# A change to a kernel

A Trainium2 kernel in Tile for eight cores. Each change is traced through the code before it is run; then its result is given, and at the end why.

## The inputs

From the reference program:

~~~python
kernel_name = 'mk_adj_resnorm_d2_adj_128_db3c4a'
def setup_float32(seed: int = 0):
    np.random.seed(seed)
    _w = jnp.asarray
    def _rec_inputs():
        import jax
        import jax.numpy as jnp
        _gk = jax.random.key(0)
        x = -0.003407 + 1.001 * jax.random.normal(jax.random.fold_in(_gk, 1), (2708, 128), jnp.float32)
        _a = jax.random.bernoulli(jax.random.fold_in(_gk, 2), 0.0014771, (2708, 2708))
        _a = jnp.logical_or(_a, jnp.swapaxes(_a, -1, -2))
        _a = jnp.logical_or(_a, jnp.eye(2708, dtype=bool))
        _af = _a.astype(jnp.float32)
        _af = _af * jax.random.uniform(jax.random.fold_in(_gk, 3), (2708, 2708), jnp.float32, 0.05, 5.06092)
        adj = _af
        return x, adj
    x, adj = _rec_inputs()
    def _L0_gnn_setup():
        import jax, jax.numpy as jnp
        import numpy as np
        N = 1024
        D = 128
        H = 8
        key = jax.random.key(0)
        ks = jax.random.split(key, 7)
        s = (D * H) ** (-0.5)
        return {'x': jax.random.normal(ks[0], (N, D), dtype=jnp.float32), 'spatial_encoding': jax.random.normal(ks[1], (N, N), dtype=jnp.float32), 'edge_encoding': jax.random.normal(ks[2], (N, N), dtype=jnp.float32), 'Wq': jax.random.normal(ks[3], (D * H, D), dtype=jnp.float32) * s, 'Wk': jax.random.normal(ks[4], (D * H, D), dtype=jnp.float32) * s, 'Wv': jax.random.normal(ks[5], (D * H, D), dtype=jnp.float32) * s, 'Wo': jax.random.normal(ks[6], (D, D * H), dtype=jnp.float32) * s}
    _L0_gnn_all = _L0_gnn_setup()
    _L0_gnn_in = {k: v for k, v in _L0_gnn_all.items() if k in ('Wq', 'Wk', 'Wv', 'Wo', )}
    del _L0_gnn_all
    def _L1_gnn_setup():
        import jax, jax.numpy as jnp
        import numpy as np
        N = 16384
        DIM_IN = 128
        DIM_OUT = 128
        HIDDEN = (DIM_IN + DIM_OUT) // 2
        def gcn(x, adj, W, b):
            return adj @ (x @ W) + b
        key = jax.random.key(0)
        ks = jax.random.split(key, 8)
        s_in = 1.0 / np.sqrt(DIM_IN)
        s_h = 1.0 / np.sqrt(HIDDEN)
        return {'x': jax.random.normal(ks[0], (N, DIM_IN), dtype=jnp.float32), 'adj': jax.random.uniform(ks[1], (N, N), dtype=jnp.float32) * (1.0 / N), 'W2': jax.random.uniform(ks[2], (DIM_IN, HIDDEN), minval=-s_in, maxval=s_in, dtype=jnp.float32), 'b2': jnp.zeros((HIDDEN,), dtype=jnp.float32), 'W4': jax.random.uniform(ks[3], (HIDDEN, DIM_OUT), minval=-s_h, maxval=s_h, dtype=jnp.float32), 'b4': jnp.zeros((DIM_OUT,), dtype=jnp.float32), 'res_w': jax.random.uniform(ks[4], (DIM_OUT, HIDDEN), minval=-s_h, maxval=s_h, dtype=jnp.float32), 'res_b': jax.random.uniform(ks[5], (DIM_OUT,), minval=-s_h, maxval=s_h, dtype=jnp.float32)}
    _L1_gnn_all = _L1_gnn_setup()
    _L1_gnn_in = {k: v for k, v in _L1_gnn_all.items() if k in ('W2', 'b2', 'W4', 'b4', 'res_w', 'res_b', )}
    del _L1_gnn_all
    return {
        "x": x,
        "adj": adj,
        "L0_gnn_Wq": _L0_gnn_in["Wq"],
        "L0_gnn_Wk": _L0_gnn_in["Wk"],
        "L0_gnn_Wv": _L0_gnn_in["Wv"],
        "L0_gnn_Wo": _L0_gnn_in["Wo"],
        "L1_gnn_W2": _L1_gnn_in["W2"],
        "L1_gnn_b2": _L1_gnn_in["b2"],
        "L1_gnn_W4": _L1_gnn_in["W4"],
        "L1_gnn_b4": _L1_gnn_in["b4"],
        "L1_gnn_res_w": _L1_gnn_in["res_w"],
        "L1_gnn_res_b": _L1_gnn_in["res_b"],
    }
def setup_inputs():
    return {k: jnp.asarray(v).astype(jnp.bfloat16) for k, v in setup_float32(0).items()}
~~~

## The kernel

This version passes the check below.

~~~python
import contextlib
import math
import concourse.bass as bass
import concourse.tile as tile
from concourse import mybir
from concourse.masks import make_identity
from concourse.kernels.custom_comms.mesh import tile_mesh_allgather_device
F32 = mybir.dt.float32
I32 = mybir.dt.int32
BF16 = mybir.dt.bfloat16
ACT = mybir.ActivationFunctionType
ALU = mybir.AluOpType
GROUPS = [list(range(8))]
N = 2708
D = 128
HD = 8
NH = 16
MT = 118
NT = 23
NB = 22
BW = 124
NCOL = NB * BW
ACOL = NCOL + 8
NDV = 4 * BW
NAC = NCOL - NDV
ROWS = 339
SLOT = NH * N
QL = 352 * 128
SR = 352
EPS = 1e-5
SHIFT = -40.0
DVSH = -1.25
C3 = -0.10644614
R2, R1, R0 = -4.62983328, -2.01651622, 3.60291525
FSCALE = math.exp(127.0 * math.log(2.0) - 90.0) * C3
ITILES = [(0, 128), (128, 128), (256, 83)]
def input_shard_spec():
    return {"x": (("core_a", "core_b"), None)}
def mrows(t):
    return MT if t < N - NT * (MT - 1) else MT - 1
def kernel(tc, ins, outs):
    nc = tc.nc
    with contextlib.ExitStack() as es:
        Kernel(tc, ins, outs, es).build()
class Kernel:
    def __init__(self, tc, ins, outs, es):
        self.tc, self.nc, self.ins, self.out, self.es = tc, tc.nc, ins, outs[0], es
    def build(self):
        self.alloc()
        self.loads()
        self.prologue()
        self.attention()
        self.tail()
    def dram(self, name, shape):
        return self.nc.dram_tensor(name, shape, BF16)
    def alloc(self):
        nc, tc, es = self.nc, self.tc, self.es
        self.pid = nc.partition_id()
        self.par = self.pid % 2
        self.q_d = {k: self.dram(k + "t_d", [8, QL]) for k in "qkv"}
        self.ao_d = self.dram("ao_d", [(64 + ROWS * 128 + 64) * 8])
        self.bx_d = self.dram("bx_d", [1024])
        self.bg_d = self.dram("bg_d", [10, 1024])
        self.px_d = self.dram("px_d", [64 + ROWS * 128 + 64])
        self.py_d = self.dram("py_d", [64 + ROWS * 128 + 64])
        self.gx_d = self.dram("gx_d", [8 * SR * 128])
        self.gy_d = self.dram("gy_d", [N * 128])
        self.y2_d = self.dram("y2_d", [SR, 128])
        self.g2_d = self.dram("g2_d", [8 * SR, 128])
        self.z_d = self.dram("z_d", [SR, 128])
        self.g3_d = self.dram("g3_d", [8 * SR, 128])
        big = self.big = es.enter_context(tc.sbuf_pool(name="big", bufs=1))
        self.psc = es.enter_context(tc.psum_pool(name="psc", bufs=2))
        self.psd = es.enter_context(tc.psum_pool(name="psd", bufs=1))
        self.A = big.tile([128, NT, ACOL], BF16, name="A")
        self.W = [big.tile([128, NT, 128], BF16, name=f"W{i}") for i in range(2)]
        self.P = [big.tile([128, NCOL + 4], BF16, name=f"P{i}") for i in range(2)]
        self.V = big.tile([128, NT, NH, HD + 1], BF16, name="V")
        self.QP = big.tile([128, NCOL], BF16, name="QP")
        self.KP = big.tile([128, NT * MT], BF16, name="KP")
        self.ident = big.tile([128, 128], BF16, name="ident")
        self.ident2 = big.tile([128, 128], BF16, name="ident2")
        self.xr = big.tile([128, 3, 128], BF16, name="xr")
        self.WoT = big.tile([128, 8, 128], BF16, name="WoT")
        self.W2 = big.tile([128, 128], BF16, name="W2")
        self.W4 = big.tile([128, 128], BF16, name="W4")
        self.rWT = big.tile([128, 128], BF16, name="rWT")
        self.b2f = big.tile([128, 1], F32, name="b2f")
        self.bb = big.tile([128, 128], F32, name="bb")
        self.epsb = big.tile([128, 1], F32, name="epsb")
    def sc(self):
        return self.psc.tile([128, 1536], F32, name="sc")
    def b1(self, k):
        return self.psd.tile([128, 512], F32, name=("dv", "pv")[k % 2])
    def loads(self):
        nc, ins = self.nc, self.ins
        st = self.st = contextlib.ExitStack()
        self.stg = st.enter_context(self.tc.sbuf_pool(name="stg", bufs=3))
        self.st1 = st.enter_context(self.tc.sbuf_pool(name="st1", bufs=1))
        self.wl = {}
        nc.vector.memset(self.xr[64:128, 2, :], 0.0)
        for nm in "qkv":
            self.wl[nm] = self.st1.tile([128, 8, 128], BF16, name="l" + nm)
        self.wol = self.st1.tile([128, 8, 128], BF16, name="wol")
        self.rW = self.st1.tile([128, 128], BF16, name="rW")
        nc.scalar.dma_start(out=self.wl["q"][:], in_=ins["L0_gnn_Wq"].rearrange("(j h) d -> j h d", h=8))
        x, par = ins["x"], self.par
        for it, r0, nr in ((0, 0, 128), (1, 0, 128), (2, 0, 80), (2, 80, 3)):
            i0 = ITILES[it][0]
            nc.gpsimd.dma_start(out=self.xr[r0:r0 + nr, it, :], in_=x[bass.ds(par * 338 + i0 + r0, nr), :])
        nc.scalar.dma_start(out=self.wl["k"][:], in_=ins["L0_gnn_Wk"].rearrange("(j h) d -> j h d", h=8))
        nc.scalar.dma_start(out=self.wl["v"][:], in_=ins["L0_gnn_Wv"].rearrange("(j h) d -> j h d", h=8))
        nc.scalar.dma_start(out=self.wol[:], in_=ins["L0_gnn_Wo"].rearrange("o (c f) -> o c f", c=8))
        b2 = self.st1.tile([128, 1], BF16, name="b2")
        b4b = self.st1.tile([128, 128], BF16, name="b4b")
        rbb = self.st1.tile([128, 128], BF16, name="rbb")
        make_identity(nc, self.ident[:])
        nc.gpsimd.dma_start(out=self.W2[:], in_=ins["L1_gnn_W2"][:, :])
        nc.gpsimd.dma_start(out=self.W4[:], in_=ins["L1_gnn_W4"][:, :])
        nc.gpsimd.dma_start(out=self.rW[:], in_=ins["L1_gnn_res_w"][:, :])
        nc.gpsimd.dma_start(out=b2[:], in_=ins["L1_gnn_b2"].rearrange("(p o) -> p o", o=1))
        nc.gpsimd.dma_start(out=b4b[:], in_=ins["L1_gnn_b4"].rearrange("(o f) -> o f", o=1).to_broadcast([128, 128]))
        nc.gpsimd.dma_start(out=rbb[:], in_=ins["L1_gnn_res_b"].rearrange("(o f) -> o f", o=1).to_broadcast([128, 128]))
        self.b2, self.b4b, self.rbb = b2, b4b, rbb
    def adj_load(self, j):
        nc, adj = self.nc, self.ins["adj"]
        adjv = adj[0:2706, :].rearrange("(p j) m -> j p m", j=NB)
        s = self.stg.tile([128, N], BF16, name="ast")
        if j < 3:
            nc.vector.memset(s[96:128, :], 0.0)
        nc.sync.dma_start(out=s[0:112, :], in_=adjv[j, 0:112])
        nc.sync.dma_start(out=s[112:123, :], in_=adjv[j, 112:123])
        if j < 2:
            nc.sync.dma_start(out=s[123:124, :], in_=self.ins["adj"][2706 + j:2707 + j, :])
        return s
    def adj_block(self, j):
        nc, A = self.nc, self.A
        s = self.adj_load(j)
        cw = BW if j < 2 else BW - 1
        ps = self.sc()
        pb = ps[:].bitcast(BF16)
        full = N - NT * (MT - 1)
        for t in range(NT):
            mt = mrows(t)
            nc.tensor.transpose(pb[0:mt, t * 128:t * 128 + cw],
                                s[0:cw, t:t + NT * (mt - 1) + 1:NT], self.ident[0:cw, 0:cw])
        pbv = pb.rearrange("a (t c) -> a t c", c=128)
        nc.vector.tensor_copy(A[0:MT, 0:full, j * BW:j * BW + cw], pbv[0:MT, 0:full, 0:cw])
        nc.vector.tensor_copy(A[0:MT - 1, full:NT, j * BW:j * BW + cw], pbv[0:MT - 1, full:NT, 0:cw])
    def prologue(self):
        nc, tc = self.nc, self.tc
        A, W, P, V, QP, KP = self.A, self.W, self.P, self.V, self.QP, self.KP
        ident = self.ident
        xT = self.st1.tile([128, 3, 128], BF16, name="xT")
        pb = self.b1(0)[:].bitcast(BF16)
        for it in range(3):
            nc.tensor.transpose(pb[:, it * 128:it * 128 + 128], self.xr[:, it, :], ident[:])
        nc.vector.tensor_copy(xT[:].rearrange("a i j -> a (i j)"), pb[:, 0:384])
        kk = 1
        dq = {"q": nc.scalar, "k": nc.scalar, "v": nc.gpsimd}
        for nm in "qkv":
            T = self.st1.tile([128, 8, 128], BF16, name="T")
            pb = self.b1(kk)[:].bitcast(BF16)
            kk += 1
            for h in range(8):
                nc.tensor.transpose(pb[:, h * 128:(h + 1) * 128], self.wl[nm][:, h, :], ident[:])
            nc.vector.tensor_copy(T[:].rearrange("a h j -> a (h j)"), pb[:, 0:1024])
            sb = self.wl[nm]
            for it in range(3):
                sb = self.st1.tile([128, 1024], BF16, name="qsb", bufs=2)
                for hf in range(2):
                    ps = self.b1(kk)
                    kk += 1
                    nc.tensor.matmul(ps[:], xT[:, it, :],
                                     T[:, 4 * hf:4 * hf + 4, :].rearrange("a h j -> a (h j)"),
                                     start=True, stop=True)
                    dst = sb[:, hf * 512:(hf + 1) * 512]
                    nc.scalar.activation(dst, ps[:], ACT.Copy, scale=float(D) ** -0.5 if nm == "q" else 1.0)
                nr = 128 if it < 2 else 96
                dq[nm].dma_start(
                    out=self.q_d[nm][:, it * 16384:it * 16384 + nr * 128].rearrange("h (i j) -> i h j", j=128),
                    in_=sb[0:nr, :].rearrange("i (h j) -> i h j", j=128))
        nc.vector.tensor_scalar(self.ident2[:], ident[:], 2.0, None, ALU.mult)
        nc.vector.memset(self.epsb[:], EPS)
        zr = self.zr = self.big.tile([16, 1728], BF16, name="zr")
        ones = self.st1.tile([1, 342], BF16, name="ones")
        nc.gpsimd.memset(zr[:], 0.0)
        nc.gpsimd.memset(ones[:], 1.0)
        dvr = self.st1.tile([1, NDV], BF16, name="dvr")
        nc.gpsimd.memset(dvr[:], DVSH)
        cw = self.st1.tile([2, 128], BF16, name="cw")
        S = {"q": W[1][:].rearrange("a t c -> a (t c)")[:, 0:N], "k": P[0][:, 0:N], "v": P[1][:, 0:N]}
        for nm in "qkv":
            for h in range(8):
                dq[nm].dma_start(
                    out=S[nm][16 * h:16 * h + 16, :],
                    in_=self.q_d[nm][h, bass.ds(self.par * 64, SLOT)].rearrange("(d n) -> d n", n=N))
        qpv = QP[:].rearrange("a (j q) -> a j q", q=BW)
        nc.vector.memset(qpv[:, :, 123], 0.0)
        nc.vector.tensor_copy(qpv[:, :, 0:123], S["q"][:, 0:2706].rearrange("a (p j) -> a j p", j=NB))
        nc.vector.tensor_copy(qpv[:, 0:2, 123], S["q"][:, 2706:2708])
        kpv = KP[:].rearrange("a (t p) -> a t p", p=MT)
        pf = MT - 1
        nc.vector.memset(kpv[:, :, pf], 0.0)
        nc.vector.tensor_copy(kpv[:, :, 0:pf], S["k"][:, 0:NT * pf].rearrange("a (p t) -> a t p", t=NT))
        nc.vector.tensor_copy(kpv[:, 0:N - NT * pf, pf], S["k"][:, NT * pf:N])
        nc.gpsimd.memset(A[:, :, NCOL:ACOL], 0.0)
        nc.gpsimd.memset(W[0][:], 0.0)
        nc.gpsimd.memset(V[:], 1.0)
        nc.vector.memset(cw[:], SHIFT)
        nc.vector.memset(cw[0:1, :], 1.0)
        nc.vector.tensor_copy(W[0][0:MT, :, 0:MT], self.ident2[0:MT, 0:MT].unsqueeze(1).to_broadcast([MT, NT, MT]))
        nc.gpsimd.dma_start(out=W[0][126:128, :, :], in_=cw[:].unsqueeze(1).to_broadcast([2, NT, 128]))
        nc.gpsimd.dma_start(out=A[126:127, :, :].rearrange("a t (r c) -> a (t r) c", c=342), in_=zr[0:1, 0:342].unsqueeze(1).to_broadcast([1, NT * 8, 342]))
        nc.gpsimd.dma_start(out=A[127:128, :, :].rearrange("a t (r c) -> a (t r) c", c=342), in_=ones[:].unsqueeze(1).to_broadcast([1, NT * 8, 342]))
        nc.gpsimd.dma_start(out=A[127:128, :, NAC:NCOL], in_=dvr[:].unsqueeze(1).to_broadcast([1, NT, NDV]))
        full = N - NT * (MT - 1)
        nc.gpsimd.dma_start(out=A[117:118, full:NT, :].rearrange("a t (r c) -> a (t r) c", c=342), in_=zr[0:1, 0:342].unsqueeze(1).to_broadcast([1, (NT - full) * 8, 342]))
        Av = A[:, :, 0:NCOL].rearrange("a t (j q) -> a t j q", q=BW)
        for t in range(NT):
            nc.gpsimd.memset(Av[0:MT, t, 2:NB, BW - 1], 0.0)
        self.load_w(0)
        for t0 in range(0, NT, 4):
            t1 = min(NT, t0 + 4)
            nc.scalar.dma_start(out=A[118:126, t0:t1, 0:NCOL], in_=QP[0:128:16, :].unsqueeze(1).to_broadcast([8, t1 - t0, NCOL]))
        for j in range(4):
            self.adj_block(j)
        ps = self.sc()
        pb = ps[:].bitcast(BF16)
        for t in range(NT):
            mt = mrows(t)
            nc.tensor.transpose(pb[0:mt, t * 128:(t + 1) * 128], S["v"][:, t:t + NT * (mt - 1) + 1:NT], ident[:])
        pbv = pb.rearrange("a (t h d) -> a t d h", d=NH, h=8)
        for t0, t1, mt in ((0, full, MT), (full, NT, MT - 1)):
            nc.vector.tensor_copy(V[0:mt, t0:t1, :, 0:8], pbv[0:mt, t0:t1])
        for j in range(4, NB):
            self.adj_block(j)
        for p in P:
            nc.gpsimd.memset(p[:, NCOL:NCOL + 4], 1.0)
        nc.gpsimd.memset(W[1][:], 0.0)
        nc.vector.tensor_copy(W[1][0:MT, :, 0:MT], self.ident2[0:MT, 0:MT].unsqueeze(1).to_broadcast([MT, NT, MT]))
        nc.gpsimd.dma_start(out=W[1][126:128, :, :], in_=cw[:].unsqueeze(1).to_broadcast([2, NT, 128]))
        pb = self.b1(0)[:].bitcast(BF16)
        for c in range(8):
            nc.tensor.transpose(pb[:, c * 128:(c + 1) * 128], self.wol[:, c, :], ident[:])
        nc.vector.tensor_copy(self.WoT[:].rearrange("a h j -> a (h j)"), pb[:, 0:1024])
        pb = self.b1(0)[:].bitcast(BF16)
        nc.tensor.transpose(pb[:, 0:128], self.rW[:], ident[:])
        nc.vector.tensor_copy(self.rWT[:], pb[:, 0:128])
        nc.vector.tensor_copy(self.b2f[:], self.b2[:])
        nc.vector.tensor_tensor(self.bb[:], self.b4b[:], self.rbb[:], ALU.add)
        self.st.close()
        self.small = self.es.enter_context(tc.sbuf_pool(name="small", bufs=2, reuse_waits="tile"))
        self.one = self.es.enter_context(tc.sbuf_pool(name="one", bufs=1, reuse_waits="tile"))
    def load_w(self, d):
        w = self.W[d % 2] if not hasattr(self, "wi") else self.W[self.wi % 2]
        self.nc.scalar.dma_start(out=w[118:126, :, 0:MT],
                                 in_=self.KP[d:128:16, :].rearrange("h (t c) -> h t c", c=MT))
    def load_q(self, d, t0, t1):
        src = self.QP[d:128:16, :].unsqueeze(1).to_broadcast([8, t1 - t0, NCOL])
        self.nc.sync.dma_start(out=self.A[118:126, t0:t1, 0:NCOL], in_=src)
    def scores(self, w, t, c0, n, ps):
        for b0 in range(0, n, 512):
            nb = min(512, n - b0)
            self.nc.tensor.matmul(ps[:, b0:b0 + nb], w[:, t, :], self.A[:, t, c0 + b0:c0 + b0 + nb], start=True, stop=True)
    def act_exp(self, w, t, c0, n, p):
        mt = mrows(t)
        ps = self.sc()
        self.scores(w, t, c0, n, ps)
        self.nc.scalar.activation(p[0:mt, c0:c0 + n], ps[0:mt, 0:n], ACT.Exp)
    def dve_exp(self, w, t, c0, n, p):
        nc = self.nc
        mt = mrows(t)
        ps = self.psd.tile([128, 512], F32, name="dv")
        self.scores(w, t, c0, n, ps)
        jj = self.small.tile([128, NDV], I32, name="jj")
        gg = self.small.tile([128, NDV], I32, name="gg")
        u = self.small.tile([128, NDV], F32, name="u")
        v = self.small.tile([128, NDV], F32, name="v")
        nc.vector.tensor_scalar(jj[0:mt, 0:n], ps[0:mt, 0:n], 0.0, float(2 ** 23 / math.log(2.0)), ALU.max, ALU.mult)
        nc.vector.tensor_scalar(gg[0:mt, 0:n], jj[0:mt, 0:n], 0x7FFFFF, 0x3F800000, ALU.bitwise_and, ALU.bitwise_or)
        g = gg[:].bitcast(F32)[0:mt, 0:n]
        F = jj[:].bitcast(F32)[0:mt, 0:n]
        uu, vv = u[0:mt, 0:n], v[0:mt, 0:n]
        nc.gpsimd.tensor_scalar(uu, g, R2, FSCALE, ALU.add, ALU.mult)
        nc.gpsimd.tensor_tensor(uu, uu, F, ALU.mult)
        nc.vector.scalar_tensor_tensor(vv, g, R1, g, ALU.add, ALU.mult)
        nc.vector.scalar_tensor_tensor(p[0:mt, c0:c0 + n], vv, R0, uu, ALU.add, ALU.mult)
    def pv(self, acc, p, t, d, blocks, first, last):
        mt = mrows(t)
        for i, j in enumerate(blocks):
            self.nc.tensor.matmul(acc[:, j * 9:(j + 1) * 9], p[0:mt, j * BW:j * BW + 128], self.V[0:mt, t, d, :],
                                  start=(first and i == 0), stop=(last and i == len(blocks) - 1), skip_group_check=True)
    def attention(self):
        nc = self.nc
        order = [0, 15] + list(range(1, 15))
        self.wi = 0
        k = 0
        for idx, d in enumerate(order):
            w = self.W[idx % 2]
            if idx + 1 < NH:
                self.wi = idx + 1
                self.load_w(order[idx + 1])
            acc = self.psd.tile([128, 512], F32, name="pv")
            nxt = order[idx + 1] if idx + 1 < NH else None
            if idx == 0:
                for b0, b1 in ((0, 4), (4, 11), (11, 22)):
                    for t in range(NT):
                        p = self.P[k % 2]
                        k += 1
                        if b1 == NB:
                            self.dve_exp(w, t, NAC, NDV, p)
                        self.act_exp(w, t, b0 * BW, min(b1 * BW, NAC) - b0 * BW, p)
                        self.pv(acc, p, t, d, range(b0, b1), b0 == 0 and t == 0, b0 == 11 and t == NT - 1)
                        if b0 == 11 and (t % 4 == 3 or t == NT - 1):
                            self.load_q(nxt, t - t % 4, t + 1)
            else:
                for t in range(NT):
                    p = self.P[k % 2]
                    k += 1
                    self.dve_exp(w, t, NAC, NDV, p)
                    self.act_exp(w, t, 0, NAC // 2, p)
                    self.act_exp(w, t, NAC // 2, NAC // 2, p)
                    self.pv(acc, p, t, d, range(NB), t == 0, t == NT - 1)
                    if nxt is not None and (t % 4 == 3 or t == NT - 1):
                        self.load_q(nxt, t - t % 4, t + 1)
            self.finish(d, acc)
            if idx == 1:
                self.exchange()
            if d == 7:
                self.proj(0)
            if d == 13:
                self.proj(1)
        self.proj(2)
    def finish(self, d, acc):
        nc = self.nc
        o = self.small.tile([128, NB, 9], F32, name="of")
        nc.vector.tensor_copy(o[:].rearrange("a j h -> a (j h)"), acc[:, 0:NB * 9])
        rz = self.small.tile([128, NB], F32, name="rz")
        nc.vector.reciprocal(rz[:], o[:, :, 8])
        O = self.small.tile([128, NB, 8], BF16, name="O")
        nc.vector.tensor_tensor(O[:], o[:, :, 0:8], rz[:].unsqueeze(2).to_broadcast([128, NB, 8]), ALU.mult)
        b = (64 + d * N) * 8
        for r0, nr in ((0, 112), (112, 11)):
            nc.sync.dma_start(out=self.ao_d[b + r0 * 176:b + (r0 + nr) * 176].rearrange("(p f) -> p f", f=176),
                              in_=O[r0:r0 + nr].rearrange("a j h -> a (j h)"))
        nc.scalar.dma_start(out=self.ao_d[b + 123 * 176:b + 123 * 176 + 16].rearrange("(p f) -> p f", p=1),
                            in_=O[123:124, 0:2].rearrange("a j h -> a (j h)"))
    def exchange(self):
        nc = self.nc
        def r4(ap):
            return ap.rearrange("(a b) -> a b", a=4)
        lo, hi = 64 * 8, (64 + SLOT) * 8
        nc.gpsimd.dma_start(out=r4(self.bx_d[0:512]), in_=r4(self.ao_d[lo:lo + 512]))
        nc.gpsimd.dma_start(out=r4(self.bx_d[512:1024]), in_=r4(self.ao_d[hi - 512:hi]))
        tile_mesh_allgather_device(self.tc, self.bg_d[1:9, :], self.bx_d[:], replica_groups=GROUPS)
        nc.gpsimd.dma_start(out=self.ao_d[hi:hi + 512].rearrange("(a b) -> a b", a=1),
                            in_=self.bg_d[bass.ds(self.pid - self.par + 2, 1), 0:512])
        nc.gpsimd.dma_start(out=self.ao_d[0:512].rearrange("(a b) -> a b", a=1),
                            in_=self.bg_d[bass.ds(self.pid - self.par + 1, 1), 512:1024])
    def layernorm(self, h, ni, dst):
        nc = self.nc
        st = self.small.tile([128, 6], F32, name="st")
        mv = self.small.tile([128, 2], F32, name="mv")
        rs = self.small.tile([128, 2], F32, name="rs")
        nc.vector.bn_stats(st[0:ni, :], h)
        nc.vector.bn_aggr(mv[0:ni, :], st[0:ni, :])
        nc.scalar.activation(rs[0:ni, 0:1], mv[0:ni, 1:2], ACT.Sqrt, bias=self.epsb[0:ni, :])
        nc.vector.reciprocal(rs[0:ni, 1:2], rs[0:ni, 0:1])
        nc.vector.tensor_scalar(dst, h, mv[0:ni, 0:1], rs[0:ni, 1:2], ALU.subtract, ALU.mult)
    def proj(self, it):
        nc = self.nc
        ident = self.ident
        par = self.par
        i0, ni = ITILES[it]
        parts = [(0, ni)] if ni == 128 else [(0, 80), (80, 3)]
        ao = self.one.tile([128, 1024], BF16, name="ao")
        for r0, nr in parts:
            nc.sync.dma_start(out=ao[r0:r0 + nr, :],
                              in_=self.ao_d[bass.ds(512 - par * 512 + (i0 + r0) * 1024, nr * 1024)].rearrange("(i f) -> i f", f=1024))
        pb = self.sc()[:].bitcast(BF16)
        for c in range(8):
            nc.tensor.transpose(pb[:, c * 128:c * 128 + ni], ao[0:ni, c * 128:(c + 1) * 128], ident[0:ni, 0:ni])
        aoT = self.one.tile([128, 8, 128], BF16, name="aoT")
        nc.vector.tensor_copy(aoT[:, :, 0:ni], pb[:, 0:1024].rearrange("a (c i) -> a c i", c=8)[:, :, 0:ni])
        pj = self.sc()
        for c in range(8):
            nc.tensor.matmul(pj[0:ni, 0:128], aoT[:, c, 0:ni], self.WoT[:, c, :], start=(c == 0), stop=(c == 7))
        h = self.small.tile([128, 128], F32, name="h")
        nc.vector.tensor_tensor(h[0:ni, :], pj[0:ni, 0:128], self.xr[0:ni, it, :], ALU.add)
        x1 = self.small.tile([128, 128], BF16, name="x1")
        self.layernorm(h[0:ni, :], ni, x1[0:ni, :])
        pb = self.sc()[:].bitcast(BF16)
        nc.tensor.transpose(pb[:, 0:ni], x1[0:ni, :], ident[0:ni, 0:ni])
        x1T = self.small.tile([128, 128], BF16, name="x1T")
        nc.vector.tensor_copy(x1T[:, 0:ni], pb[:, 0:ni])
        py = self.sc()
        nc.tensor.matmul(py[0:ni, 0:128], x1T[:, 0:ni], self.W2[:], start=True, stop=True)
        y1 = self.small.tile([128, 128], BF16, name="y1")
        nc.vector.tensor_copy(y1[0:ni, :], py[0:ni, 0:128])
        for r0, nr in parts:
            for src, dst in ((y1, self.py_d), (x1, self.px_d)):
                nc.sync.dma_start(out=dst[bass.ds(64 - par * 64 + (i0 + r0) * 128, nr * 128)].rearrange("(i f) -> i f", f=128),
                                  in_=src[r0:r0 + nr, :])
    def shard_cols(self, t):
        v = self.A[:, t, bass.ds(self.pid * 16, 16)]
        return bass.AP(v.tensor, v.offset, [list(v.ap[0]), [BW, NB], [1, 16]], runtime_checks=v.runtime_checks)
    def gcn(self, g, y):
        nc = self.nc
        full = N - NT * (MT - 1)
        nc.sync.dma_start(out=y[0:MT - 1].rearrange("a t f -> a (t f)"),
                          in_=g[0:(MT - 1) * NT * 128].rearrange("(p f) -> p f", f=NT * 128))
        nc.scalar.dma_start(out=y[MT - 1:MT, 0:full].rearrange("a t f -> a (t f)"),
                            in_=g[(MT - 1) * NT * 128:N * 128].rearrange("(a f) -> a f", a=1))
        ps = self.sc()
        for t in range(NT):
            nc.tensor.matmul(ps[:, 0:SR], y[:, t, :], self.shard_cols(t), start=(t == 0), stop=(t == NT - 1))
        return ps[:, 0:SR].rearrange("a (j q) -> a q j", q=16)
    def tail(self):
        nc, tc = self.nc, self.tc
        ident = self.ident
        tail = self.one
        y, y2 = self.W
        for w in (y, y2):
            nc.gpsimd.memset(w[96:128], 0.0)
        tile_mesh_allgather_device(tc, self.gy_d[:], self.py_d[64:64 + SLOT], replica_groups=GROUPS)
        tile_mesh_allgather_device(tc, self.gx_d[0:N * 128], self.px_d[64:64 + SLOT], replica_groups=GROUPS)
        lps = self.gcn(self.gy_d, y)
        lhT = tail.tile([128, SR], BF16, name="lhT")
        nc.scalar.activation(lhT[:].rearrange("a (q j) -> a q j", q=16), lps, ACT.Identity, bias=self.b2f[:])
        lv = lhT[:].rearrange("a (p k) -> a k p", k=4)
        ps = self.sc()
        for k in range(4):
            nc.tensor.matmul(ps[0:88, k * 128:(k + 1) * 128], lv[:, k, :], self.W4[:], start=True, stop=True)
        y2s = tail.tile([88, 512], BF16, name="y2s")
        nc.vector.tensor_copy(y2s[:], ps[0:88, 0:512])
        nc.sync.dma_start(out=self.y2_d[:, :].rearrange("(p k) f -> p (k f)", k=4), in_=y2s[:])
        tile_mesh_allgather_device(tc, self.g2_d[:, :], self.y2_d[:, :], replica_groups=GROUPS)
        nc.gpsimd.dma_start(out=self.gx_d[N * 128:8 * SR * 128].rearrange("(a b) -> a b", b=1728),
                            in_=self.zr[0:8, 0:1728])
        x1s = tail.tile([88, 512], BF16, name="x1s")
        nc.gpsimd.dma_start(out=x1s[:], in_=self.gx_d[bass.ds(self.pid * (SR * 128), SR * 128)].rearrange("(p f) -> p f", f=512))
        base = tail.tile([88, 4, 128], F32, name="base")
        ps = self.sc()
        for k in range(4):
            nc.tensor.matmul(ps[0:88, k * 128:(k + 1) * 128], lv[:, k, :], self.rWT[:], start=True, stop=True)
        bf = base[:].rearrange("a k f -> a (k f)")
        nc.vector.tensor_tensor(bf, ps[0:88, 0:512], x1s[:], ALU.add)
        nc.vector.tensor_tensor(base[:], base[:], self.bb[0:88, :].unsqueeze(1).to_broadcast([88, 4, 128]), ALU.add)
        cps = self.gcn(self.g2_d[:, :].rearrange("a b -> (a b)"), y2)
        cT = tail.tile([128, SR], BF16, name="cT")
        nc.vector.tensor_copy(cT[:].rearrange("a (q j) -> a q j", q=16), cps)
        cv = cT[:].rearrange("a (p k) -> a k p", k=4)
        pb = self.sc()[:].bitcast(BF16)
        for k in range(4):
            nc.tensor.transpose(pb[0:88, k * 128:(k + 1) * 128], cv[:, k, :], ident[:])
        nc.vector.tensor_tensor(bf, pb[0:88, 0:512], bf, ALU.add)
        z = tail.tile([88, 4, 128], BF16, name="z")
        st = tail.tile([88, 4, 6], F32, name="st4")
        mv = tail.tile([88, 4, 2], F32, name="mv4")
        rs = tail.tile([88, 2, 4], F32, name="rs4")
        for k in range(4):
            nc.vector.bn_stats(st[:, k, :], base[:, k, :])
        for k in range(4):
            nc.vector.bn_aggr(mv[:, k, :], st[:, k, :])
        nc.scalar.activation(rs[:, 0, :], mv[:, :, 1], ACT.Sqrt, bias=self.epsb[0:88, :])
        nc.vector.reciprocal(rs[:, 1, :], rs[:, 0, :])
        for k in range(4):
            nc.vector.tensor_scalar(z[:, k, :], base[:, k, :], mv[:, k, 0:1], rs[:, 1, k:k + 1], ALU.subtract, ALU.mult)
        nc.sync.dma_start(out=self.z_d[:, :].rearrange("(p k) f -> p (k f)", k=4), in_=z[:].rearrange("a k f -> a (k f)"))
        tile_mesh_allgather_device(tc, self.g3_d[:, :], self.z_d[:, :], replica_groups=GROUPS)
        out, g3 = self.out, self.g3_d
        for e, a, b in ((nc.sync, 0, 1344), (nc.scalar, 1344, 2704)):
            e.dma_start(out=out[a:b, :].rearrange("(a b) f -> a (b f)", a=16), in_=g3[a:b, :].rearrange("(a b) f -> a (b f)", a=16))
        nc.scalar.dma_start(out=out[2704:2708, :], in_=g3[2704:2708, :])
~~~

## The check

Each version is built for the chip and then run in the instruction-level simulator with its race detector on. The run must end, and the outputs must be finite and agree with the reference within bounds. A version can fail by a data race, a semaphore race, a deadlock, NaN or inf, wrong values, a read of memory that it has not written, or a refusal by the build. The simulator fills memory that was never written with NaN and refuses most reads of bytes that still belong to an earlier tile. Tile gives a tile its slot at its first write; tiles of one tag take their slots in the order in which the code first writes them, while other ready work may be reordered; a deadlock over slots is found when the kernel is built. The race detector takes semaphore waits and drains, with what follows from them, as order. Queue order serves between TensorE's matmuls and transposes, except in the row-tile case below; on another engine it does not order a compute instruction's write after an earlier compute instruction's read, whatever the distance. It also counts as data races, when nothing orders them, two engines on one PSUM bank and 32-partition quadrant, reads included; two matmuls from different row tiles of one tiling mode into one bank and quadrant; and two Pool instructions in which different Q7 cores both read or both write the same 16 partitions, the cores being counted from each operand's start partition. A wait on an engine's compute instruction covers its earlier compute instructions. Most reads of SBUF or PSUM bytes last written under another tensor's name are refused, padding included.

## Change 1, to the kernel above

~~~diff
--- before.py
+++ after.py
@@ -74,7 +74,9 @@
         self.psd = es.enter_context(tc.psum_pool(name="psd", bufs=1))
         self.A = big.tile([128, NT, ACOL], BF16, name="A")
         self.W = [big.tile([128, NT, 128], BF16, name=f"W{i}") for i in range(2)]
-        self.P = [big.tile([128, NCOL + 4], BF16, name=f"P{i}") for i in range(2)]
+        self.PAB = big.tile([128, 3, NAC + 4], BF16, name="PAB")
+        self.PA = [self.PAB[:, i, :] for i in range(3)]
+        self.PD = [big.tile([128, NDV + 4], BF16, name=f"PD{i}") for i in range(3)]
         self.V = big.tile([128, NT, NH, HD + 1], BF16, name="V")
         self.QP = big.tile([128, NCOL], BF16, name="QP")
         self.KP = big.tile([128, NT * MT], BF16, name="KP")
@@ -87,7 +89,6 @@
         self.rWT = big.tile([128, 128], BF16, name="rWT")
         self.b2f = big.tile([128, 1], F32, name="b2f")
         self.bb = big.tile([128, 128], F32, name="bb")
-        self.epsb = big.tile([128, 1], F32, name="epsb")
     def sc(self):
         return self.psc.tile([128, 1536], F32, name="sc")
     def b1(self, k):
@@ -149,7 +150,7 @@
         nc.vector.tensor_copy(A[0:MT - 1, full:NT, j * BW:j * BW + cw], pbv[0:MT - 1, full:NT, 0:cw])
     def prologue(self):
         nc, tc = self.nc, self.tc
-        A, W, P, V, QP, KP = self.A, self.W, self.P, self.V, self.QP, self.KP
+        A, W, V, QP, KP = self.A, self.W, self.V, self.QP, self.KP
         ident = self.ident
         xT = self.st1.tile([128, 3, 128], BF16, name="xT")
         pb = self.b1(0)[:].bitcast(BF16)
@@ -181,15 +182,15 @@
                     out=self.q_d[nm][:, it * 16384:it * 16384 + nr * 128].rearrange("h (i j) -> i h j", j=128),
                     in_=sb[0:nr, :].rearrange("i (h j) -> i h j", j=128))
         nc.vector.tensor_scalar(self.ident2[:], ident[:], 2.0, None, ALU.mult)
-        nc.vector.memset(self.epsb[:], EPS)
-        zr = self.zr = self.big.tile([16, 1728], BF16, name="zr")
+        zr = self.zr = self.big.tile([16, 864], BF16, name="zr")
         ones = self.st1.tile([1, 342], BF16, name="ones")
         nc.gpsimd.memset(zr[:], 0.0)
         nc.gpsimd.memset(ones[:], 1.0)
         dvr = self.st1.tile([1, NDV], BF16, name="dvr")
         nc.gpsimd.memset(dvr[:], DVSH)
         cw = self.st1.tile([2, 128], BF16, name="cw")
-        S = {"q": W[1][:].rearrange("a t c -> a (t c)")[:, 0:N], "k": P[0][:, 0:N], "v": P[1][:, 0:N]}
+        pab = self.PAB[:].rearrange("a i c -> a (i c)")
+        S = {"q": W[1][:].rearrange("a t c -> a (t c)")[:, 0:N], "k": pab[:, 0:N], "v": pab[:, N:2 * N]}
         for nm in "qkv":
             for h in range(8):
                 dq[nm].dma_start(
@@ -235,8 +236,10 @@
             nc.vector.tensor_copy(V[0:mt, t0:t1, :, 0:8], pbv[0:mt, t0:t1])
         for j in range(4, NB):
             self.adj_block(j)
-        for p in P:
-            nc.gpsimd.memset(p[:, NCOL:NCOL + 4], 1.0)
+        for p in self.PA:
+            nc.gpsimd.memset(p[:, NAC:NAC + 4], 1.0)
+        for p in self.PD:
+            nc.gpsimd.memset(p[:, NDV:NDV + 4], 1.0)
         nc.gpsimd.memset(W[1][:], 0.0)
         nc.vector.tensor_copy(W[1][0:MT, :, 0:MT], self.ident2[0:MT, 0:MT].unsqueeze(1).to_broadcast([MT, NT, MT]))
         nc.gpsimd.dma_start(out=W[1][126:128, :, :], in_=cw[:].unsqueeze(1).to_broadcast([2, NT, 128]))
@@ -254,7 +257,7 @@
         self.one = self.es.enter_context(tc.sbuf_pool(name="one", bufs=1, reuse_waits="tile"))
     def load_w(self, d):
         w = self.W[d % 2] if not hasattr(self, "wi") else self.W[self.wi % 2]
-        self.nc.scalar.dma_start(out=w[118:126, :, 0:MT],
+        self.nc.sync.dma_start(out=w[118:126, :, 0:MT],
                                  in_=self.KP[d:128:16, :].rearrange("h (t c) -> h t c", c=MT))
     def load_q(self, d, t0, t1):
         src = self.QP[d:128:16, :].unsqueeze(1).to_broadcast([8, t1 - t0, NCOL])
@@ -268,70 +271,127 @@
         ps = self.sc()
         self.scores(w, t, c0, n, ps)
         self.nc.scalar.activation(p[0:mt, c0:c0 + n], ps[0:mt, 0:n], ACT.Exp)
-    def dve_exp(self, w, t, c0, n, p):
-        nc = self.nc
-        mt = mrows(t)
+    def dve_scores(self, w, t):
         ps = self.psd.tile([128, 512], F32, name="dv")
-        self.scores(w, t, c0, n, ps)
+        self.scores(w, t, NAC, NDV, ps)
+        return ps
+    def dve_split(self, t, ps):
+        nc, mt = self.nc, mrows(t)
         jj = self.small.tile([128, NDV], I32, name="jj")
         gg = self.small.tile([128, NDV], I32, name="gg")
         u = self.small.tile([128, NDV], F32, name="u")
+        nc.vector.tensor_scalar(jj[0:mt, :], ps[0:mt, 0:NDV], 0.0, float(2 ** 23 / math.log(2.0)), ALU.max, ALU.mult)
+        nc.vector.tensor_scalar(gg[0:mt, :], jj[0:mt, :], 0x7FFFFF, 0x3F800000, ALU.bitwise_and, ALU.bitwise_or)
+        g = gg[:].bitcast(F32)[0:mt, :]
+        nc.gpsimd.tensor_scalar(u[0:mt, :], g, R2, FSCALE, ALU.add, ALU.mult)
+        nc.gpsimd.tensor_tensor(u[0:mt, :], u[0:mt, :], jj[:].bitcast(F32)[0:mt, :], ALU.mult)
+        return g, u
+    def dve_poly(self, t, g):
         v = self.small.tile([128, NDV], F32, name="v")
-        nc.vector.tensor_scalar(jj[0:mt, 0:n], ps[0:mt, 0:n], 0.0, float(2 ** 23 / math.log(2.0)), ALU.max, ALU.mult)
-        nc.vector.tensor_scalar(gg[0:mt, 0:n], jj[0:mt, 0:n], 0x7FFFFF, 0x3F800000, ALU.bitwise_and, ALU.bitwise_or)
-        g = gg[:].bitcast(F32)[0:mt, 0:n]
-        F = jj[:].bitcast(F32)[0:mt, 0:n]
-        uu, vv = u[0:mt, 0:n], v[0:mt, 0:n]
-        nc.gpsimd.tensor_scalar(uu, g, R2, FSCALE, ALU.add, ALU.mult)
-        nc.gpsimd.tensor_tensor(uu, uu, F, ALU.mult)
-        nc.vector.scalar_tensor_tensor(vv, g, R1, g, ALU.add, ALU.mult)
-        nc.vector.scalar_tensor_tensor(p[0:mt, c0:c0 + n], vv, R0, uu, ALU.add, ALU.mult)
-    def pv(self, acc, p, t, d, blocks, first, last):
         mt = mrows(t)
-        for i, j in enumerate(blocks):
-            self.nc.tensor.matmul(acc[:, j * 9:(j + 1) * 9], p[0:mt, j * BW:j * BW + 128], self.V[0:mt, t, d, :],
-                                  start=(first and i == 0), stop=(last and i == len(blocks) - 1), skip_group_check=True)
+        self.nc.vector.scalar_tensor_tensor(v[0:mt, :], g, R1, g, ALU.add, ALU.mult)
+        return v
+    def dve_out(self, t, u, v, p):
+        mt = mrows(t)
+        self.nc.vector.scalar_tensor_tensor(p[0:mt, 0:NDV], v[0:mt, :], R0, u[0:mt, :], ALU.add, ALU.mult)
+    def pv(self, acc, k, t, d, blocks, first, last):
+        mt = mrows(t)
+        for j in blocks:
+            p, c = (self.PA[k % 3], j * BW) if j * BW < NAC else (self.PD[k % 3], j * BW - NAC)
+            self.nc.tensor.matmul(acc[:, j * 9:(j + 1) * 9], p[0:mt, c:c + 128], self.V[0:mt, t, d, :],
+                                  start=(first and j == blocks[0]), stop=(last and j == blocks[-1]), skip_group_check=True)
     def attention(self):
         nc = self.nc
-        order = [0, 15] + list(range(1, 15))
-        self.wi = 0
+        order = self.order = [0, 15] + list(range(1, 15))
+        NA = NAC // BW
+        eng = mybir.EngineType
+        self.wi = 1
+        self.load_w(order[1])
+        self.accs = {0: self.psd.tile([128, 512], F32, name="pv")}
         k = 0
-        for idx, d in enumerate(order):
-            w = self.W[idx % 2]
-            if idx + 1 < NH:
-                self.wi = idx + 1
-                self.load_w(order[idx + 1])
-            acc = self.psd.tile([128, 512], F32, name="pv")
-            nxt = order[idx + 1] if idx + 1 < NH else None
-            if idx == 0:
-                for b0, b1 in ((0, 4), (4, 11), (11, 22)):
-                    for t in range(NT):
-                        p = self.P[k % 2]
-                        k += 1
-                        if b1 == NB:
-                            self.dve_exp(w, t, NAC, NDV, p)
-                        self.act_exp(w, t, b0 * BW, min(b1 * BW, NAC) - b0 * BW, p)
-                        self.pv(acc, p, t, d, range(b0, b1), b0 == 0 and t == 0, b0 == 11 and t == NT - 1)
-                        if b0 == 11 and (t % 4 == 3 or t == NT - 1):
-                            self.load_q(nxt, t - t % 4, t + 1)
-            else:
-                for t in range(NT):
-                    p = self.P[k % 2]
-                    k += 1
-                    self.dve_exp(w, t, NAC, NDV, p)
-                    self.act_exp(w, t, 0, NAC // 2, p)
-                    self.act_exp(w, t, NAC // 2, NAC // 2, p)
-                    self.pv(acc, p, t, d, range(NB), t == 0, t == NT - 1)
-                    if nxt is not None and (t % 4 == 3 or t == NT - 1):
-                        self.load_q(nxt, t - t % 4, t + 1)
-            self.finish(d, acc)
-            if idx == 1:
-                self.exchange()
-            if d == 7:
-                self.proj(0)
-            if d == 13:
-                self.proj(1)
-        self.proj(2)
+        for b0, b1 in ((0, 4), (4, 11), (11, NA)):
+            for t in range(NT):
+                self.act_exp(self.W[0], t, b0 * BW, (b1 - b0) * BW, self.PA[k % 3])
+                self.pv(self.accs[0], k, t, 0, range(b0, b1), b0 == 0 and t == 0, False)
+                k += 1
+        for t in range(NT):
+            g, u = self.dve_split(t, self.dve_scores(self.W[0], t))
+            self.dve_out(t, u, self.dve_poly(t, g), self.PD[k % 3])
+            self.pv(self.accs[0], k, t, 0, range(NA, NB), False, t == NT - 1)
+            k += 1
+            if t % 4 == 3 or t == NT - 1:
+                self.load_q(order[1], t - t % 4, t + 1)
+        self.finish(0, self.accs[0])
+        base = k
+        steps = [(i, t) for i in range(1, NH) for t in range(NT)]
+        half = NA // 2
+        queue = []
+        state = {"acc": None, "hold": 0}
+        pend = {}
+        todo = {}
+        def later(step, fn):
+            todo.setdefault(step, []).append(fn)
+        def products(slot, budget):
+            while queue and budget:
+                ready, s, j = queue[0]
+                i, t = steps[s]
+                first, last = (t == 0 and j == 0), (t == NT - 1 and j == NB - 1)
+                if ready > slot or (first and state["hold"] > slot):
+                    return
+                queue.pop(0)
+                budget -= 1
+                if first:
+                    state["acc"] = self.psd.tile([128, 512], F32, name="pv")
+                self.pv(state["acc"], base + s, t, order[i], [j], first, last)
+                if last:
+                    self.finish(order[i], state["acc"])
+                    state["hold"] = slot + 2
+                    self.after_head(i, lambda n, fn: later(slot // 2 + n, fn))
+        with self.tc.manual_schedule(engines={eng.PE, eng.DVE, eng.Activation}):
+            psn = self.dve_scores(self.W[1], 0)
+            for s in range(len(steps) + 3):
+                live = s < len(steps)
+                if live:
+                    i, t = steps[s]
+                    w, p = self.W[i % 2], self.PA[(base + s) % 3]
+                    self.act_exp(w, t, 0, half * BW, p)
+                products(2 * s, 11 if live else 99)
+                if live:
+                    self.act_exp(w, t, half * BW, NAC - half * BW, p)
+                    g, u = self.dve_split(t, psn)
+                if s - 1 in pend:
+                    self.dve_out(*pend.pop(s - 1))
+                if live:
+                    v = self.dve_poly(t, g)
+                    pend[s] = (t, u, v, self.PD[(base + s) % 3])
+                    for slot, js in ((2 * s + 2, range(0, half)), (2 * s + 3, range(half, NA)), (2 * s + 4, range(NA, NB))):
+                        queue.extend((slot, s, j) for j in js)
+                    queue.sort(key=lambda e: (steps[e[1]][0], e[0], e[1], e[2]))
+                for fn in todo.pop(s, []):
+                    fn()
+                if s + 1 < len(steps):
+                    i1, t1 = steps[s + 1]
+                    psn = self.dve_scores(self.W[i1 % 2], t1)
+                products(2 * s + 1, 12 if live else 99)
+                if live and i + 1 < NH:
+                    if t == 1:
+                        self.wi = i + 1
+                        self.load_w(order[i + 1])
+                    if t % 4 == 3 or t == NT - 1:
+                        self.load_q(order[i + 1], t - t % 4, t + 1)
+            for s in sorted(todo):
+                for fn in todo[s]:
+                    fn()
+        assert not queue
+        for f in self.proj(2):
+            f()
+    def after_head(self, i, later):
+        if i == 1:
+            self.exchange()
+        for it, j in ((0, 8), (1, 14)):
+            if i == j:
+                for n, f in enumerate(self.proj(it)):
+                    later(4 * n, f)
     def finish(self, d, acc):
         nc = self.nc
         o = self.small.tile([128, NB, 9], F32, name="of")
@@ -344,7 +404,7 @@
         for r0, nr in ((0, 112), (112, 11)):
             nc.sync.dma_start(out=self.ao_d[b + r0 * 176:b + (r0 + nr) * 176].rearrange("(p f) -> p f", f=176),
                               in_=O[r0:r0 + nr].rearrange("a j h -> a (j h)"))
-        nc.scalar.dma_start(out=self.ao_d[b + 123 * 176:b + 123 * 176 + 16].rearrange("(p f) -> p f", p=1),
+        nc.sync.dma_start(out=self.ao_d[b + 123 * 176:b + 123 * 176 + 16].rearrange("(p f) -> p f", p=1),
                             in_=O[123:124, 0:2].rearrange("a j h -> a (j h)"))
     def exchange(self):
         nc = self.nc
@@ -358,50 +418,68 @@
                             in_=self.bg_d[bass.ds(self.pid - self.par + 2, 1), 0:512])
         nc.gpsimd.dma_start(out=self.ao_d[0:512].rearrange("(a b) -> a b", a=1),
                             in_=self.bg_d[bass.ds(self.pid - self.par + 1, 1), 512:1024])
-    def layernorm(self, h, ni, dst):
+    def layernorm(self, h, dst, np, nk):
         nc = self.nc
-        st = self.small.tile([128, 6], F32, name="st")
-        mv = self.small.tile([128, 2], F32, name="mv")
-        rs = self.small.tile([128, 2], F32, name="rs")
-        nc.vector.bn_stats(st[0:ni, :], h)
-        nc.vector.bn_aggr(mv[0:ni, :], st[0:ni, :])
-        nc.scalar.activation(rs[0:ni, 0:1], mv[0:ni, 1:2], ACT.Sqrt, bias=self.epsb[0:ni, :])
-        nc.vector.reciprocal(rs[0:ni, 1:2], rs[0:ni, 0:1])
-        nc.vector.tensor_scalar(dst, h, mv[0:ni, 0:1], rs[0:ni, 1:2], ALU.subtract, ALU.mult)
+        st = self.small.tile([128, 4, 6], F32, name="st")
+        mv = self.small.tile([128, 4, 2], F32, name="mv")
+        q = self.small.tile([128, 3, 4], F32, name="nq")
+        for k in range(nk):
+            nc.vector.bn_stats(st[0:np, k, :], h[:, k, :])
+        for k in range(nk):
+            nc.vector.bn_aggr(mv[0:np, k, :], st[0:np, k, :])
+        v, y, t = (q[0:np, k, 0:nk] for k in range(3))
+        nc.vector.tensor_scalar(v, mv[0:np, 0:nk, 1], EPS, None, ALU.add)
+        nc.vector.tensor_scalar(y.bitcast(I32), v.bitcast(I32), -0.5, 1597463007.0, ALU.mult, ALU.add)
+        for _ in range(3):
+            nc.vector.tensor_tensor(t, y, y, ALU.mult)
+            nc.vector.tensor_tensor(t, t, v, ALU.mult)
+            nc.vector.tensor_scalar(t, t, -0.5, 1.5, ALU.mult, ALU.add)
+            nc.vector.tensor_tensor(y, y, t, ALU.mult)
+        for k in range(nk):
+            nc.vector.tensor_scalar(dst[:, k, :], h[:, k, :], mv[0:np, k, 0:1], q[0:np, 1, k:k + 1], ALU.subtract, ALU.mult)
     def proj(self, it):
         nc = self.nc
         ident = self.ident
         par = self.par
         i0, ni = ITILES[it]
         parts = [(0, ni)] if ni == 128 else [(0, 80), (80, 3)]
-        ao = self.one.tile([128, 1024], BF16, name="ao")
-        for r0, nr in parts:
-            nc.sync.dma_start(out=ao[r0:r0 + nr, :],
-                              in_=self.ao_d[bass.ds(512 - par * 512 + (i0 + r0) * 1024, nr * 1024)].rearrange("(i f) -> i f", f=1024))
-        pb = self.sc()[:].bitcast(BF16)
-        for c in range(8):
-            nc.tensor.transpose(pb[:, c * 128:c * 128 + ni], ao[0:ni, c * 128:(c + 1) * 128], ident[0:ni, 0:ni])
-        aoT = self.one.tile([128, 8, 128], BF16, name="aoT")
-        nc.vector.tensor_copy(aoT[:, :, 0:ni], pb[:, 0:1024].rearrange("a (c i) -> a c i", c=8)[:, :, 0:ni])
-        pj = self.sc()
-        for c in range(8):
-            nc.tensor.matmul(pj[0:ni, 0:128], aoT[:, c, 0:ni], self.WoT[:, c, :], start=(c == 0), stop=(c == 7))
-        h = self.small.tile([128, 128], F32, name="h")
-        nc.vector.tensor_tensor(h[0:ni, :], pj[0:ni, 0:128], self.xr[0:ni, it, :], ALU.add)
-        x1 = self.small.tile([128, 128], BF16, name="x1")
-        self.layernorm(h[0:ni, :], ni, x1[0:ni, :])
-        pb = self.sc()[:].bitcast(BF16)
-        nc.tensor.transpose(pb[:, 0:ni], x1[0:ni, :], ident[0:ni, 0:ni])
-        x1T = self.small.tile([128, 128], BF16, name="x1T")
-        nc.vector.tensor_copy(x1T[:, 0:ni], pb[:, 0:ni])
-        py = self.sc()
-        nc.tensor.matmul(py[0:ni, 0:128], x1T[:, 0:ni], self.W2[:], start=True, stop=True)
-        y1 = self.small.tile([128, 128], BF16, name="y1")
-        nc.vector.tensor_copy(y1[0:ni, :], py[0:ni, 0:128])
-        for r0, nr in parts:
-            for src, dst in ((y1, self.py_d), (x1, self.px_d)):
-                nc.sync.dma_start(out=dst[bass.ds(64 - par * 64 + (i0 + r0) * 128, nr * 128)].rearrange("(i f) -> i f", f=128),
-                                  in_=src[r0:r0 + nr, :])
+        T = {}
+        def bank():
+            return self.psd.tile([128, 512], F32, name="dv")
+        def load():
+            ao = T["ao"] = self.one.tile([128, 1024], BF16, name="ao")
+            for r0, nr in parts:
+                nc.sync.dma_start(out=ao[r0:r0 + nr, :],
+                                  in_=self.ao_d[bass.ds(512 - par * 512 + (i0 + r0) * 1024, nr * 1024)].rearrange("(i f) -> i f", f=1024))
+        def flip():
+            pb = bank()[:].bitcast(BF16)
+            for c in range(8):
+                nc.tensor.transpose(pb[:, c * 128:c * 128 + ni], T["ao"][0:ni, c * 128:(c + 1) * 128], ident[0:ni, 0:ni])
+            aoT = T["aoT"] = self.one.tile([128, 8, 128], BF16, name="aoT")
+            nc.vector.tensor_copy(aoT[:, :, 0:ni], pb[:, 0:1024].rearrange("a (c i) -> a c i", c=8)[:, :, 0:ni])
+        def norm():
+            pj = bank()
+            for c in range(8):
+                nc.tensor.matmul(pj[0:ni, 0:128], T["aoT"][:, c, 0:ni], self.WoT[:, c, :], start=(c == 0), stop=(c == 7))
+            h = self.small.tile([128, 128], F32, name="h")
+            nc.vector.tensor_tensor(h[0:ni, :], pj[0:ni, 0:128], self.xr[0:ni, it, :], ALU.add)
+            x1 = T["x1"] = self.small.tile([128, 128], BF16, name="x1")
+            self.layernorm(h[0:ni, :].unsqueeze(1), x1[0:ni, :].unsqueeze(1), ni, 1)
+        def flip1():
+            pb = bank()[:].bitcast(BF16)
+            nc.tensor.transpose(pb[:, 0:ni], T["x1"][0:ni, :], ident[0:ni, 0:ni])
+            x1T = T["x1T"] = self.small.tile([128, 128], BF16, name="x1T")
+            nc.vector.tensor_copy(x1T[:, 0:ni], pb[:, 0:ni])
+        def store():
+            py = bank()
+            nc.tensor.matmul(py[0:ni, 0:128], T["x1T"][:, 0:ni], self.W2[:], start=True, stop=True)
+            y1 = self.small.tile([128, 128], BF16, name="y1")
+            nc.vector.tensor_copy(y1[0:ni, :], py[0:ni, 0:128])
+            for r0, nr in parts:
+                for src, dst in ((y1, self.py_d), (T["x1"], self.px_d)):
+                    nc.sync.dma_start(out=dst[bass.ds(64 - par * 64 + (i0 + r0) * 128, nr * 128)].rearrange("(i f) -> i f", f=128),
+                                      in_=src[r0:r0 + nr, :])
+        return [load, flip, norm, flip1, store]
     def shard_cols(self, t):
         v = self.A[:, t, bass.ds(self.pid * 16, 16)]
         return bass.AP(v.tensor, v.offset, [list(v.ap[0]), [BW, NB], [1, 16]], runtime_checks=v.runtime_checks)
@@ -436,8 +514,8 @@
         nc.vector.tensor_copy(y2s[:], ps[0:88, 0:512])
         nc.sync.dma_start(out=self.y2_d[:, :].rearrange("(p k) f -> p (k f)", k=4), in_=y2s[:])
         tile_mesh_allgather_device(tc, self.g2_d[:, :], self.y2_d[:, :], replica_groups=GROUPS)
-        nc.gpsimd.dma_start(out=self.gx_d[N * 128:8 * SR * 128].rearrange("(a b) -> a b", b=1728),
-                            in_=self.zr[0:8, 0:1728])
+        nc.gpsimd.dma_start(out=self.gx_d[N * 128:8 * SR * 128].rearrange("(a b) -> a b", b=864),
+                            in_=self.zr[:])
         x1s = tail.tile([88, 512], BF16, name="x1s")
         nc.gpsimd.dma_start(out=x1s[:], in_=self.gx_d[bass.ds(self.pid * (SR * 128), SR * 128)].rearrange("(p f) -> p f", f=512))
         base = tail.tile([88, 4, 128], F32, name="base")
@@ -456,17 +534,7 @@
             nc.tensor.transpose(pb[0:88, k * 128:(k + 1) * 128], cv[:, k, :], ident[:])
         nc.vector.tensor_tensor(bf, pb[0:88, 0:512], bf, ALU.add)
         z = tail.tile([88, 4, 128], BF16, name="z")
-        st = tail.tile([88, 4, 6], F32, name="st4")
-        mv = tail.tile([88, 4, 2], F32, name="mv4")
-        rs = tail.tile([88, 2, 4], F32, name="rs4")
-        for k in range(4):
-            nc.vector.bn_stats(st[:, k, :], base[:, k, :])
-        for k in range(4):
-            nc.vector.bn_aggr(mv[:, k, :], st[:, k, :])
-        nc.scalar.activation(rs[:, 0, :], mv[:, :, 1], ACT.Sqrt, bias=self.epsb[0:88, :])
-        nc.vector.reciprocal(rs[:, 1, :], rs[:, 0, :])
-        for k in range(4):
-            nc.vector.tensor_scalar(z[:, k, :], base[:, k, :], mv[:, k, 0:1], rs[:, 1, k:k + 1], ALU.subtract, ALU.mult)
+        self.layernorm(base[:], z[:], 88, 4)
         nc.sync.dma_start(out=self.z_d[:, :].rearrange("(p k) f -> p (k f)", k=4), in_=z[:].rearrange("a k f -> a (k f)"))
         tile_mesh_allgather_device(tc, self.g3_d[:, :], self.z_d[:, :], replica_groups=GROUPS)
         out, g3 = self.out, self.g3_d
~~~

### Trace

1. Hunks in diff order:
   - `alloc`: `P` (2 × `[128, 2732]`) becomes `PAB` `[128, 3, 2236]` with views `PA`, plus three `PD` `[128, 500]`. `epsb` goes.
   - `prologue`: `zr` shrinks to `[16, 864]`. The staging of k and v moves to `pab[:, 0:N]` and `pab[:, N:2*N]`. The pad memsets go to `PA` and `PD`.
   - `load_w` and the last store of `finish` move to the sync queue.
   - `dve_exp` splits into `dve_scores`, `dve_split`, `dve_poly` and `dve_out`. `pv` picks `PA[k % 3]` or `PD[k % 3]` by the block's column.
   - `attention`: head 0 has three ACT passes and a fourth DVE pass. The other heads run a software pipeline under `manual_schedule`.
   - `layernorm` uses an integer seed and three Newton steps. `proj` becomes five closures on tag "dv".
   - `tail`: the `gx_d` fill is by 864, and the norm is shared.

2. Constants: NCOL = 22·124 = 2728, NDV = 496, NAC = 2232, NA = 18, half = 9. A `PA` row is 2236 columns, so `PAB` holds 6708 columns per partition.

3. Does SBUF still hold the prologue? Bytes per partition, padded to 32:
   - big: A 125856, W 11776, PAB 13440, PD 3072, V 6624, QP 5472, KP 5440, identities 512, xr 768, WoT 2048, three weights 768, b2f 32, bb 512, zr 1728. Sum: 178048.
   - stg: 3·5440 = 16320.
   - st1: l* 6144, wol 2048, rW 256, b2 32, b4b and rbb 512, xT 768, T 2048, qsb 4096, ones 704, dvr 992, cw 256. Sum: 17856.
   - Total: 212224, against 224 − 16 = about 208 KiB by the Trainium skill's SBUF page, about 212,800. It fits by about 600 bytes. Later, small (about 21 KB) and one (about 11 KB) replace 34 KB.

4. `zr` in the tail: the gap is (2816 − 2708)·128 = 13824 = 16·864, and `zr[:]` has exactly 16 rows of 864, all memset. The broadcasts use `zr[0:1, 0:342]`. Closed.

5. Staging: `pab[:, 0:2708]` and `pab[:, 2708:5416]` lie within 6708. Each head h writes 16 partitions, so all 128 partitions of columns 0..5415 are written. The pad memsets write columns 2232..2235 of each third, which in `pab` numbers are 2232..2235, 4468..4471 and 6704..6707. They are in the code after the v transposes, and where they share bytes with the staging, Tile orders them. What remains unwritten after the prologue is `pab` columns 5416..6703, which is `PA[2]` columns 944..2231.

6. Does head 0 read any of that before writing it? `self.pv(self.accs[0], k, t, 0, range(b0, b1), ...)` reads `p[0:mt, c:c + 128]` with c = 124·j. A block is 124 columns wide, so each read takes four columns beyond its block.
   - First pass, blocks 0..3: exp writes 0..495, and block 3 reads 372..499. The extra 496..499 are `pab` 496.., 2732.. and 4968.. for the three thirds. All lie below 5416, so they hold finite staged k or v.
   - Second pass, blocks 4..10: exp writes 496..1363 and block 10 reads 1240..1367. The extra 1364..1367 are `pab` 1364.. for `PA[0]`, 3600.. for `PA[1]`, and 4472 + 1364 = 5836.. for `PA[2]`. The last range is in the unwritten part.

7. When is `PA[2]` used in the second pass? The first pass takes k = 0..22, so the second begins at k = 23, and 23 % 3 = 2. Its very first trip, t = 0, uses `PA[2]`. Before that `PA[2]` received, at k = 2, 5, ..., 20, only columns 0..495; then at k = 23, columns 496..1363. The write of 1364 onward is `act_exp` in the third pass, k = 46..68, with the first `PA[2]` trip at k = 47. The code places it after, and the same bytes tie that write behind the earlier read, so no schedule can bring it forward.

8. Could the earlier version have relied on the same thing safely? There `P[0]` and `P[1]` each held a full 2708-column staging, so the extra columns 1364..1367 were finite. Packing three 2236-wide rows over 5416 staged columns removes that cover for the third row alone. No memset of the whole `PAB` appears among the printed lines.

9. What follows: at k = 23 the block 10 matmul has 118 rows and 128 stationary columns, of which columns 124..127 are NaN fill. The product puts NaN into `acc` partitions 124..127, columns 90..98. `finish` copies all 128 partitions into `o`, takes the reciprocal and multiplies. Only rows 0..123 of `O` reach DRAM, so the NaN would not reach the output, yet the read of never-written bytes itself happens on every core.

10. Third pass, j = 17: it reads 2108..2235, with exp to 2231 and the pad 1.0 at 2232. `PD` block 21 reads 372..499 with pad 496..499. Closed. In the pipeline each step writes `PA` 0..2231 before its products are released, so the extras there are finite.

11. `PA` and `PD` reuse: at step s, `p` index is (base + s) % 3, and products for step s are queued for slots 2s + 2 to 2s + 4. The rewrite three steps later follows in code, and Tile adds the wait. PSUM is 2·3 + 2 = 8 banks, as before. `proj` borrows tag "dv", whose `psn` tile is consumed by `dve_split` before the closures run and re-requested after them.

12. Does the shared `layernorm` seed its root correctly? The seed is −0.5·bits + 1597463007, which goes through fp32 with a rounding of at most 64 in the bits; three Newton steps absorb that. `nq` row 1 is y, and `q[0:np, 1, k:k + 1]` reads it. Closed.

13. Ranking: the read in steps 6 and 7 is certain on every schedule and comes early in head 0, before the pipelined heads. The forecast is a refusal for a read of unwritten `PA[2]` columns 1364..1367. A report of it as NaN on the way is the nearest alternative, being the same event seen one instruction later.

Verdict before the run: it reads memory that it has not written, or goes out of bounds (chance of passing: 8 in 100).

### Result

The version read memory that it had not written, or went out of bounds.

~~~text
concourse.bass_interp.WorkerFailure: Worker process crashed during simulation: 1 (exit code 1), 2 (exit code 1), 3 (exit code 1), 4 (exit code 1), 5 (exit code 1), 6 (exit code 1), 7 (exit code 1), 8 (exit code 1)
Worker 1 raised RuntimeError: Attempt to read data for sbuf tensor PAB_113 (id: 9) accessed memory that's partially uninitialized
(The other workers' errors are in this exception's `raised`, and on stderr.)
~~~

## Trying a fix

Steps 6 and 7 found it: `PAB_113` is the `PAB` tile, and block 10 at k = 23 takes `PA[2]` columns 1364..1367, `pab` 5836..5839. A repair must write the unstaged remainder before attention; one memset beside the pad memsets does so.

~~~diff
--- before.py
+++ after.py
@@ -237,4 +237,5 @@
         for j in range(4, NB):
             self.adj_block(j)
+        nc.gpsimd.memset(pab[:, 2 * N:3 * (NAC + 4)], 1.0)
         for p in self.PA:
             nc.gpsimd.memset(p[:, NAC:NAC + 4], 1.0)
~~~

Staging writes `pab` 0..5415 and the memset 5416..6707, so every `PAB` column is initialized without more space. The overwritten pads keep 1.0, and neighbours' columns reach only discarded accumulator rows 124..127. At a head change the held products need slots 2s + 6 and 2s + 7, and step s + 1 is emitted just before its `PA` rewrite at 2s + 8. The untested pipeline, its races and the new root remain the main risk. Chance of passing: 80 in 100.

The patched version passed the check.

The run confirms that defining `pab` columns 5416..6707 is enough, and that the pipelined heads, the moved queues and the new root pass the check (the patched version was not run on a chip). The patch cures the fault with a write in the prologue and gives up no part of the change. Narrowing the read in `pv` to 124 columns is another place, but `finish` reads all 128 accumulator partitions and would need narrowing too. So "must write the unstaged remainder" was too strong: of those columns head 0 reads only `pab` 5836..5839 before it writes them.

## Why change 1 failed

The rule, that a matmul may not read never-written bytes, comes from the check and the message. It holds even where the product of those bytes is thrown away. Before the change each `P` held its own 2708 staged columns, which covered the four-column overruns at the end of head 0's first two passes; in the third, block 21 ran into the 1.0 pad at 2728..2731.

By the code a chip would give the same output: the stray columns reach only accumulator partitions 124..127, and `finish` stores rows 0..123. Only the checker objects (not run on a chip).

The trace in hindsight. Steps 6 and 7 decided it, and recounted they hold, as do the 212224 bytes of step 3, the 13824 elements of step 4 and the ranges of step 10.

Step 1 is loose in "five closures on tag "dv"": `load` requests no bank, so four of the five use it. The verdict did not rest on that.

The first result settles the doubt left in step 13: the simulator refuses the read itself, before any NaN is reported. That run did not show whether the pipeline order of step 11 holds; the patched version ran through all heads and passed.

To carry over. When separate buffers are packed into one tile whose old staging used to fill them, recount which columns of each new slice are still written before the first over-wide read, using the slice index of that very trip.
